# A change to a kernel

A Trainium2 kernel in raw Bass. Each change is traced through the code before it is run; then its result is given, and at the end why.

## The inputs

From the reference program:

~~~python
kernel_name = 'mk_seq_preln_d4_jaxref_r8_82fd76'
~~~

The reference program's inputs, by name, type and shape:

~~~text
L0_attn_x: float32 [2, 1024, 256]
L0_attn_Wq: float32 [256, 256]
L0_attn_bq: float32 [256]
L0_attn_Wk: float32 [256, 256]
L0_attn_bk: float32 [256]
L0_attn_Wv: float32 [256, 256]
L0_attn_bv: float32 [256]
L0_attn_Wo: float32 [256, 256]
L0_attn_bo: float32 [256]
L0_ffn_in_gamma: float32 [256]
L0_ffn_in_beta: float32 [256]
L0_ffn_agg_w: float32 [256, 256]
L0_ffn_agg_b: float32 [256]
L0_ffn_pn_gamma: float32 [256]
L0_ffn_pn_beta: float32 [256]
L0_ffn_d1_w: float32 [256, 1024]
L0_ffn_d1_b: float32 [1024]
L0_ffn_d2_w: float32 [1024, 256]
L0_ffn_d2_b: float32 [256]
L0_ffn_bc_w: float32 [256, 256]
L0_ffn_bc_b: float32 [256]
L0_ffn_gate_w: float32 [256, 256]
L0_ffn_gate_b: float32 [256]
L0_ffn_out_gamma: float32 [256]
L0_ffn_out_beta: float32 [256]
L1_attn_Wq: bfloat16 [4, 256, 256]
L1_attn_bq: bfloat16 [4, 256]
L1_attn_Wk: bfloat16 [4, 256, 256]
L1_attn_bk: bfloat16 [4, 256]
L1_attn_Wv: bfloat16 [4, 256, 256]
L1_attn_bv: bfloat16 [4, 256]
L1_attn_Wo: bfloat16 [4, 256, 256]
L1_attn_bo: bfloat16 [4, 256]
L1_ffn_w_norm: float32 [256]
L1_ffn_w_router: float32 [256, 32]
L1_ffn_w_gate: float32 [32, 256, 176]
L1_ffn_w_up: float32 [32, 256, 176]
L1_ffn_w_down: float32 [32, 176, 256]
L1_ffn_sw_gate: float32 [256, 704]
L1_ffn_sw_up: float32 [256, 704]
L1_ffn_sw_down: float32 [704, 256]
L1_ffn_w_shared_gate: float32 [256, 1]
L2_attn_ln_w: float32 [256]
L2_attn_ln_b: float32 [256]
L2_attn_in_proj_w: float32 [1288, 256]
L2_attn_dt_bias: float32 [8]
L2_attn_A_log: float32 [8]
L2_attn_Dp: float32 [8]
L2_attn_norm_w: float32 [512]
L2_attn_out_proj_w: float32 [256, 512]
L2_attn_fc1_w: float32 [1024, 256]
L2_attn_fc1_b: float32 [1024]
L2_attn_fc2_w: float32 [256, 1024]
L2_attn_fc2_b: float32 [256]
L2_ffn_gate_w: float32 [8, 256]
L2_ffn_expert_gate: float32 [8, 176, 256]
L2_ffn_expert_up: float32 [8, 176, 256]
L2_ffn_expert_down: float32 [8, 256, 176]
L2_ffn_shared_gate: float32 [352, 256]
L2_ffn_shared_up: float32 [352, 256]
L2_ffn_shared_down: float32 [256, 352]
L3_attn_w_qkvz: float32 [8192, 256]
L3_attn_w_ba: float32 [64, 256]
L3_attn_conv_w: float32 [6144, 1, 4]
L3_attn_A_log: float32 [32]
L3_attn_dt_bias: float32 [32]
L3_attn_norm_weight: float32 [64]
L3_attn_w_out: float32 [256, 2048]
L3_ffn_w_gate_up: float32 [2048, 256]
L3_ffn_w_proj: float32 [256, 1024]
~~~

## The kernel

This version passes the check below. Parts that the changes do not touch are left out, as marked.

~~~python
import numpy as np
from contextlib import ExitStack
import concourse.bass as bass
from concourse import mybir
FIRST_STAGE, LAST_STAGE = 0, 7
F32 = mybir.dt.float32
BF16 = mybir.dt.bfloat16
I32 = mybir.dt.int32
U32 = mybir.dt.uint32
ALU = mybir.AluOpType
ACT = mybir.ActivationFunctionType
AX = mybir.AxisListType
P = 128
B, S, H = 2, 1024, 256
T = B * S
NT = T // P
KC = H // P
BANK = 512
# ... lines 19 to 24 left out
        self.hT = sb("h_normT", [P, KC, T])
# ... lines 26 to 28 left out
        self.ps = es.enter_context(nc.psum_tensor("ps", [P, 8, BANK], F32))
# ... lines 30 to 84 left out
        h_ready, turned, copied = ph.sem("h"), ph.sem("turned"), ph.sem("copied")
# ... lines 86 to 124 left out
def attention0(core):
    nc, ps, hT, dram = core.nc, core.ps, core.hT, core.dram
    with Phase(core, "a0") as ph:
# ... lines 128 to 130 left out
        wo = ph.sb("wo", [P, HF0, PA0, H])
# ... lines 132 to 156 left out
        NPF = len(pairs) // HF0
# ... lines 158 to 160 left out
        NVW = NT // 2
        beside = {5 * n + 4: n for n in range(NPF + NVW)}
# ... lines 163 to 203 left out
            def project(n):
                f, i, c = pairs[n]
                bank = 2 * (n % 4) if f == 0 else 6
                if f == 0 and n >= 4:
                    pe.wait_ge(rotd, 2 * (n - 4) + 2)
                if f == 1:
                    pe.wait_ge(rotd, 2 * n)
                pe.wait_ge(wload1 if f else wload0, 16)
                for s in range(2):
                    for k in range(KC):
                        last = pe.matmul(ps[:, bank + s, :], wqk[:, f, k, 2 * c + s, :], hT[:, k, i * BANK:(i + 1) * BANK],
                                         start=(k == 0), stop=(k == KC - 1))
                last.then_inc(proj, 1)
# ... lines 217 to 285 left out
            def values(n):
                w, kt = rounds[n]
                f, b, qb, p = windows[w]
                c0 = first_col(w, kt)
                if kt == 0 and w >= 2:
                    pe.wait_ge(o_norm, w - 1)
                for s in range(4):
                    if s % 2 == 0:
                        pe.wait_ge(probs, 2 * n + s // 2 + 1)
                    head = 8 * f + 2 * s + p
                    last = pe.matmul(ps[strips(s), 6 + w % 2, c0:BANK], v[:, b * NQ + kt, head * VS:head * VS + VW],
                                     prob[:, (2 * n + s // 2) % 3, s % 2, c0:BANK], start=(kt == 0), stop=(kt == last_kt(w)),
                                     tile_position=(0, VW * s))
                    if s % 2:
                        last.then_inc(pv_done, 1)
# ... lines 301 to 370 left out
            def values(n):
                dve.wait_ge(vproj, n + 1)
                if n == 0:
                    dve.wait_ge(const2, 16 * 4)
                d = v[:, 2 * n:2 * n + 2, 0:NH0 * VS].rearrange("p t (h d) -> p t h d", d=VS)[:, :, :, 0:D0]
                for j in range(2):
                    last = dve.tensor_tensor(d[:, j], ps[:, 6 + n % 2, j * H:(j + 1) * H].rearrange("p (h d) -> p h d", d=D0),
                                             bv[:].rearrange("p (h d) -> p h d", d=D0), ALU.add)
                last.then_inc(v_done, 1)
# ... lines 380 to 411 left out
    wo = np.zeros((P, HF0, PA0, H), np.float32)
# ... lines 413 to 415 left out
        rows = slice(f * P, (f + 1) * P)
# ... lines 417 to 447 left out
def thought0(core):
    nc, ps, hT, dram = core.nc, core.ps, core.hT, core.dram
    with Phase(core, "f0") as ph:
# ... lines 451 to 469 left out
        HALF = NT // B
# ... lines 471 to 565 left out
        def _(dve):
# ... lines 567 to 616 left out
            def finish(b):
                tiles = range(b * HALF, (b + 1) * HALF)
# ... lines 619 to 667 left out
    nc, ps, hT, dram = core.nc, core.ps, core.hT, core.dram
# ... lines 669 to 870 left out
    ps, hT = core.ps, core.hT
    for b, tb in enumerate(blocks):
# ... lines 873 to 897 left out
def route1(core, rows_in, wv, gidx, sgu, sd, sgate, wgu, wd):
    nc, ps, hT, dram, x1 = core.nc, core.ps, core.hT, core.dram, core.h
    with Phase(core, "r1") as ph:
        wn, wr = ph.sb("wn", [P, H]), ph.sb("wr", [P, KC, E1 + 1])
        before, base = ph.sb("before", [P, P]), ph.sb("base", [P, E1])
# ... lines 903 to 923 left out
        HALF = NT // 2
# ... lines 925 to 1004 left out
        def _(dve):
# ... lines 1006 to 1047 left out
            rows = base[:].unsqueeze(1).broadcast_to([P, NT, E1])
# ... lines 1049 to 1079 left out
def expert_rows1(core, rows_in, rows_out, wgu, wd):
    nc, ps, dram = core.nc, core.ps, core.dram
    with Phase(core, "e1") as ph:
# ... lines 1083 to 1087 left out
        turned, xT_ready, gu, silu_ready, hid_ready, down, y_ready = (
            ph.sem(n) for n in ("turned", "xT", "gu", "silu", "hid", "down", "y"))
# ... lines 1090 to 1167 left out
    nc, ps = core.nc, core.ps
# ... lines 1169 to 1243 left out
def affine_norm2(core):
    nc, ps, dram, h = core.nc, core.ps, core.dram, core.h
    with Phase(core, "n2") as ph:
# ... lines 1247 to 1249 left out
        load, stat, aggr, std_ready, own_dve, x_h, centred, scaled, h_ready, turned, copied = (
# ... lines 1251 to 1302 left out
    nc, ps, hT, dram = core.nc, core.ps, core.hT, core.dram
# ... lines 1304 to 1312 left out
        upto, after = ph.sb("upto", [P, P]), ph.sb("after", [P, P])
# ... lines 1314 to 1574 left out
    nc, ps, hT, dram = core.nc, core.ps, core.hT, core.dram
# ... lines 1576 to 1649 left out
def experts2(core):
    nc, ps, hT, dram = core.nc, core.ps, core.hT, core.dram
    NTB = T // BANK
    with Phase(core, "e2") as ph:
# ... lines 1654 to 1660 left out
        rest, part = ph.sb("rest", [P, NT, E2]), ph.sb("part", [P, NT, E2], BF16)
        wT = ph.sb("wT", [P, T], BF16)
        silu, hid = ph.sb("silu", [P, 2, BANK]), ph.sb("hid", [P, 2, RC2, BANK])
        (load_r, load, const, logit, ex_in, ex_r, own_dve, w_r, turned, wT_r, gu, silu_r, wsp, hid_r, down, x_added) = (
            ph.sem(n) for n in ("load_r", "load", "const", "logit", "ex_in", "ex", "own_dve", "w", "turned", "wT", "gu", "silu", "wsp",
                                "hid", "down", "x"))
# ... lines 1667 to 1808 left out
NH3, DK3, CH3 = 32, 64, 64
PAIRS3 = NH3 // 2
TAPS3 = 4
NC3 = S // CH3
HALF = CH3
# ... lines 1814 to 1832 left out
def gates3(core, ct, beta, gl, eg, egr, gcs):
    nc, ps, hT, dram = core.nc, core.ps, core.hT, core.dram
    with Phase(core, "b3") as ph:
# ... lines 1836 to 1843 left out
        part = lambda n: ps[:, 0:B, 0:NC3 * 2 * PAIRS3].rearrange("p b (c w i) -> p b c w i", c=NC3, w=2)[:, :, :, n, :]
# ... lines 1845 to 1852 left out
        def _(pe):
# ... lines 1854 to 1867 left out
            for i, m in enumerate((UPTO, AFTER)):
                for a in range(2):
                    for h in range(2):
                        own, to = slice(64 * h, 64 * h + 64), (h + a) % 2
# ... lines 1872 to 1907 left out
def heads3(core, ct, beta, gl, eg, egr, gcs):
    nc, ps, hT, dram = core.nc, core.ps, core.hT, core.dram
    with Phase(core, "h3") as ph:
        w, wz, wo = ph.sb("w", [P, 3, KC, P]), ph.sb("wz", [P, KC, P]), ph.sb("wo", [P, H])
# ... lines 1912 to 1915 left out
        cv = ph.sb("cv", [P, 3, S])
        zs = ph.sb("zs", [P, 2, S])
        qsq = ph.sb("qsq", [P, 2, S])
        ka = [ph.sb(f"ka{n}", [P, NC3, 2, HALF]) for n in range(2)]
        vk = core.h[:].rearrange("p t n -> p (t n)").rearrange("p (b c a n) -> p b c a n", b=2, c=NC3, a=2)
        gm, dec, xT, mT, wc, u_, pT, st = (compact(n) for n in ("gm", "dec", "xT", "mT", "wc", "u", "pT", "st"))
        y, xx = ph.sb("y", [P, NC3, DB2]), ph.sb("xx", [P, 2, NC3, DB2])
        qe = [ph.sb(f"qe{b}", [P, NC3, HALF]) for b in range(2)]
        nT, sq = compact("nT"), compact("sq")
        o = ph.sb("o", [P, S])
        ssr, sse, rec, bep, kds, sqv = (ph.sb(n, [P, NC3]) for n in ("ssr", "sse", "rec", "bep", "kds", "sqv"))
# ... lines 1927 to 1935 left out
        names = ("load", "wkload", "wqload", "wvload", "wzload", "woload", "const", "proj", "ev", "pz", "zv", "cvd", "gmd", "trk", "trv", "ksqd", "own", "ssed",
                 "sqvr", "bepd", "kdd", "kev", "vev", "seg", "decd", "dbd", "egp", "egx", "qed", "qsqd", "kk", "ntd", "atd",
                 "ncd", "nqd", "ndd", "sub", "xmd", "xdd", "nx", "yd", "y4d", "xy", "xd", "tt", "xtx", "uwp", "wd", "ud", "wk", "mtd", "ptd",
                 "sp", "sd", "loc", "op", "od", "sqod", "sqa", "msp", "lnd", "rsd", "rz", "ond", "yp", "xa")
        (load, wkload, wqload, wvload, wzload, woload, const, proj, ev, pz, zv, cv_d, gm_d, trk, trv, ksq_d, own, sse_d,
         sqv_r, bep_d, kd_d, k_ev, v_ev, seg, dec_d, db_d, eg_p, egx, qe_d, qsq_d, kk, nt_d, at_d,
         nc_d, nq_d, nd_d, sub, xm_d, xd_d, nx, y_d, y4_d, xy, x_d, tt, xtx, uw_p, w_d, u_d, wk, mt_d, pt_d,
# ... lines 1943 to 1953 stand in the diff
        grp = lambda g: slice(GC3 * g, GC3 * (g + 1))
        half = lambda g: slice(BANK * g, BANK * (g + 1))
        quarter = lambda r: slice(32 * r, 32 * r + 32)
        side = lambda r: slice(32 * (r % 2), 32 * (r % 2) + 32)
# ... lines 1958 to 1960 left out
        parted = lambda v: v.rearrange("p (j a) n -> p a j n", a=2)
        each = lambda v: v.rearrange("p (j a) -> p a j", a=2)
        turned = lambda n: ps[:, n:n + 2, :].rearrange("p a (j n) -> p a j n", n=HALF)
# ... lines 1964 to 1968 left out
        by_parity = lambda v: each(v).unsqueeze(3).broadcast_to([P, 2, GC3, HALF])
        tap = lambda pr, kind, n: cw[:, at(pr), kind, n:n + 1].rearrange("p o n -> p (o n)")
        QSCALE = DK3 * 1e-3
# ... lines 1972 to 1985 left out
        def _(sp):
            def load_w(pr, kind):
                sp.dma_start(w[:, kind], dram["d3_w"][at(pr), :, kind].rearrange("o p k n -> (o p) k n")).then_inc((wkload, wqload, wvload)[kind], 16)
            def load_wz(pr):
# ... lines 1990 to 2023 stand in the diff
            def gates(f):
                n, pr, b = f
# ... lines 2026 to 2028 left out
            def scaled(f):
                n, pr, b = f
                for g in range(2):
                    pool.wait_ge(bep_d, n + 1)
                    pool.wait_ge(dec_d, 2 * n + 2)
                    pool.tensor_tensor(dec[:, grp(g), :], dec[:, grp(g), :], per_chunk(bep[:, grp(g)]), ALU.mult).then_inc(db_d, 1)
            def solve(f):
# ... lines 2036 to 2041 left out
                for k in range(DB3 - 1):
# ... lines 2043 to 2045 left out
                    part = tmp[:, 0:below * left].rearrange("p (i c) -> p i c", c=left)
# ... lines 2047 to 2056 left out
            def gated(t):
                n, pr, b = t
                for g in range(2):
                    pool.wait_ge(o_d, 2 * n + 2)
                    pool.wait_ge(zv, 2 * n + g + 1)
# ... lines 2062 to 2069 left out
            def start(f, p):
# ... lines 2071 to 2076 left out
                scaled(f)
                solve(f)
                sided(f)
                gates(p)
# ... lines 2081 to 2089 stand in the diff
                    gates(p)
            def end(t):
                squares(t)
# ... lines 2093 to 2095 left out
        def _(pe):
            pe.wait_ge(const, 3)
            def hold(sem, value):
                pe.wait_ge(sem, value)
                pe.nop(nofuse=True)
            def pair(out, lhsT, rhs, start=True, stop=True):
# ... lines 2102 to 2121 stand in the diff
                for k in range(KC):
# ... lines 2123 to 2141 stand in the diff
                for a in range(2):
                    pe.matmul(ps[:, A3 + a, :], identb[:], flat(notyet[:]), start=True, stop=False)
                for a in range(2):
                    for h in range(2):
                        to = cross(h, a)
                        last = pe.matmul(ps[rows(to), A3 + a, :], ct[rows(h), AFTER][:, rows(h)], parted(gm[rows(h)])[:, a], start=False,
                                         stop=True, tile_position=(64 * h, 64 * to))
                last.then_inc(seg, 1)
            def decay_upto(f):
                for g in range(2):
                    pe.matmul(ps[:, A3 + g, :], ct[:, SUM], flat(gm[:, grp(g), :]), start=True, stop=True).then_inc(eg_p, 1)
            def key_products(f, g):
                for c in range(GC3 * g, GC3 * (g + 1)):
                    for h in range(2):
                        to = cross(h, c)
                        last = pe.matmul(ps[rows(to), KK[g] + c % 2, c % GC3 // 2 * P:(c % GC3 // 2 + 1) * P], cv[rows(h), 0, c * CH3:(c + 1) * CH3],
                                         cv[rows(h), 0:2, c * CH3:(c + 1) * CH3], start=True, stop=True, tile_position=(64 * h, 64 * to))
                last.then_inc(kk, 1)
            def mean_square(t):
                n = t[0]
# ... lines 2162 to 2186 stand in the diff
            def inverse_above(f):
                hold(x_d, 2 * f[0] + 2)
                hold(y4_d, 2 * f[0] + 2)
                little(ABOVEB, lambda r, c: y[quarter(r), c, :], lambda r, c: xx[quarter(r), 1, c, :], ABOVE).then_inc(tt, 1)
# ... lines 2191 to 2197 stand in the diff
                decay(f)
                hold(cv_d, 6)
                hold(dec_d, 2)
                key_products(f, 0)
                hold(k_ev, 1)
# ... lines 2203 to 2219 stand in the diff
                inverse_above(f)
            def key_side(t, u, f):
                n, pr, b = u
                def values_and_keys(g):
                    for c in range(GC3 * g, GC3 * (g + 1)):
                        last = pair(lambda r: ps[r, UW[g] + c % 2, c % GC3 // 2 * P:(c % GC3 // 2 + 1) * P],
                                    lambda r: xT[r, c, :], lambda r: vk[r, b, c, :, :])
                    last.then_inc(uw_p, 1)
                def key_sums(g):
                    hold(w_d, 2 * n + g + 1)
                    hold(u_d, 2 * n + g + 1)
                    for c in range(GC3 * g, GC3 * (g + 1)):
                        for h in range(2):
                            to = cross(h, c)
# ... lines 2234 to 2245 stand in the diff
                hold(v_ev, n + 1)
                if t:
                    hold(s_d, (NC3 - 1) * n)
# ... lines 2249 to 2261 left out
                if f:
                    pe.wait_ge(at_d, 2 * f[0] + 1)
                    decay_upto(f)
                hold(mt_d, 2 * n + 2)
                hold(pt_d, 2 * n + 2)
# ... lines 2267 to 2326 stand in the diff
                        for h in range(2):
                            own = cross(h, c)
                            last = pe.matmul(ps[rows(h), D3 + c % 2, 0:HALF], ka[b][rows(own), c, 0, :], u_[rows(own), c, :],
# ... lines 2330 to 2355 left out
                res = lambda h, c: ps[rows(1 - h), C3 + c % 2, c // 2 * HALF:(c // 2 + 1) * HALF]
                if first == 0:
                    within(0)
                for c in range(first, last):
                    if c >= 1:
                        across(c)
# ... lines 2362 to 2368 stand in the diff
            def late(t, u, f, p):
                states(t, u, f, p, CUT, NC3)
            def end(t):
                n = t[0]
                pe.wait_ge(xa, 4 * n + 4)
# ... lines 2374 to 2381 stand in the diff
            start((0, 0, 0), (1, 0, 1))
            first_step = (None, (0, 0, 0), (1, 0, 1), (2, 1, 0))
            early(*first_step)
            late(*first_step)
            early((0, 0, 0), (1, 0, 1), (2, 1, 0), (3, 1, 1))
            with pe.Fori(0, PAIRS3 - 2) as i:
# ... lines 2388 to 2399 left out
        def _(act):
            act.wait_ge(load, 32)
            def projected(p, m):
                n, pr, b = p
                kind, tb = m // 2, m % 2
                act.wait_ge(proj, 6 * n + m + 1)
                src = ps[:, PROJ[m], :]
                if m == 2 and not (isinstance(n, int) and n == 0):
                    act.wait_ge(qe_d, 2 * n)
                    act.wait_ge(qsq_d, 2 * n)
                act.activation(raw[:, kind, half(tb)], src, ACT.Copy)
                act.activation(cv[:, kind, half(tb)], src, ACT.Copy, scale=tap(pr, kind, TAPS3 - 1)).then_inc(ev, 1)
            def gate_logits(u, tb):
                n, pr, b = u
                act.wait_ge(pz, 2 * n + tb + 1)
                act.activation(zs[:, b, half(tb)], ps[:, GATE[tb], :], ACT.Sigmoid).then_inc(zv, 1)
            def key_squares(f):
                n = f[0]
                act.wait_ge(trk, n + 1)
                act.activation(flat(ksq[:]), ps[:, B3:B3 + 2, :].rearrange("p a n -> p (a n)"), ACT.Square).then_inc(ksq_d, 1)
            def root_logs(f):
                act.wait_ge(sse_d, f[0] + 1)
                act.activation(sqv[:], sse[:], ACT.Ln).then_inc(sqv_r, 1)
            def roots(f):
                n = f[0]
                act.wait_ge(sqv_r, 2 * n + 1)
                act.activation(sqv[:], sqv[:], ACT.Exp, scale=0.5).then_inc(sqv_r, 1)
            def decays(f):
                n = f[0]
                act.wait_ge(seg, n + 1)
                for a in range(2):
                    act.activation(parted(dec)[:, a], ps[:, A3 + a, :].rearrange("p (j n) -> p j n", n=HALF), ACT.Exp).then_inc(dec_d, 1)
            def decays_upto(f):
                n, pr, b = f
# ... lines 2434 to 2446 stand in the diff
                for r in range(4):
                    act.activation(y[quarter(r), :, :], nT[quarter(r), :, side(r)], ACT.Copy).then_inc(nc_d, 1)
            def logs(t):
                n = t[0]
                for g in range(2):
                    act.wait_ge(ms_p, 2 * n + g + 1)
                    act.activation(flat(rs[:, grp(g), :]), ps[:, MEAN[g], :], ACT.Ln, bias=ct[:, EPSO]).then_inc(lnd, 1)
            def norms(t):
                n = t[0]
                for g in range(2):
                    act.wait_ge(lnd, 2 * n + g + 1)
                    act.activation(flat(rs[:, grp(g), :]), flat(rs[:, grp(g), :]), ACT.Exp, scale=-0.5).then_inc(rs_d, 1)
            def inverse_pieces(f):
                n = f[0]
                act.wait_ge(nx, 2 * n + 2)
                for r in (1, 3):
                    act.activation(y[quarter(r), :, :], small(BELOWB)[quarter(r)], ACT.Copy).then_inc(y4_d, 1)
                act.wait_ge(x_d, 2 * n + 2)
                for r in range(4):
                    act.activation(xT[quarter(r), :, side(r)], xx[quarter(r), 1, :, :], ACT.Copy).then_inc(xtx, 1)
                act.preload_act_table(ACT.Exp)
                act.wait_ge(tt, n + 1)
                for r in (0, 2):
                    act.activation(xT[quarter(r), :, DB2:HALF], small(ABOVEB)[quarter(r)], ACT.Copy, scale=-1.0).then_inc(xtx, 1)
            def start(f, p):
                for m in range(6):
                    projected(f, m)
                key_squares(f)
                decays(f)
                compacted(f)
# ... lines 2477 to 2483 stand in the diff
            def step(t, u, f, p):
                n, pr, b = u
                def parts(g):
                    act.wait_ge(uw_p, 2 * n + g + 1)
                    act.activation(parted(wc[:, grp(g), :]), wide(UW[g])[:, :, :, 1, :], ACT.Copy).then_inc(w_d, 1)
                    act.activation(parted(u_[:, grp(g), :]), wide(UW[g])[:, :, :, 0, :], ACT.Copy).then_inc(u_d, 1)
# ... lines 2490 to 2497 stand in the diff
                    act.wait_ge(wk, 2 * n + g + 1)
                    act.activation(parted(mT[:, grp(g), :]), wide(UW[g])[:, :, :, 0, :], ACT.Copy).then_inc(mt_d, 1)
# ... lines 2500 to 2502 left out
                if p:
                    projected(p, 0)
                    projected(p, 1)
# ... lines 2506 to 2508 left out
                    logs(t)
                if f:
# ... lines 2511 to 2523 stand in the diff
            def outputs(t, u):
                n = u[0]
                chunks = lambda v, a: v.rearrange("p (j a n) -> p a j n", a=2, n=CH3)[:, a]
                for a in range(2):
                    act.wait_ge(o_p, NC3 * n + NC3 - 1 + a)
                    if t and a == 0:
                        act.wait_ge(y_p, 4 * t[0] + 4)
                    src = ps[:, C3 + a, :].rearrange("p (j n) -> p j n", n=CH3)
                    act.activation(chunks(o[:], a), src, ACT.Copy).then_inc(o_d, 1)
                    act.activation(chunks(sqo, a), src, ACT.Square).then_inc(sqo_d, 1)
# ... lines 2534 to 2538 left out
        def _(dve):
            LINKS = 3
            dve.wait_ge(load, 32)
            def convolve(p, e):
                n, pr, b = p
                kind, back = e // 3, e % 3 + 1
                dve.wait_ge(ev, 6 * n + 2 * kind + 2)
                if back >= 2:
                    dve.wait_ge(cv_d, 9 * n + e)
                d = cv[:, kind, back:S]
                dve.scalar_tensor_tensor(out=d, in0=raw[:, kind, 0:S - back], scalar=tap(pr, kind, TAPS3 - 1 - back), in1=d,
                                         op0=ALU.mult, op1=ALU.add).then_inc(cv_d, 1)
            def keys(f):
# ... lines 2552 to 2561 left out
                dve.tensor_tensor(parted(ka[b][:, :, 0, :]), turned(B3), by_parity(kds[:]), ALU.mult).then_inc(kd_d, 1)
                dve.tensor_tensor(parted(vk[:, b, :, 1, :]), turned(B3), by_parity(scal(eg, pr, b)), ALU.mult).then_inc(k_ev, 1)
            def values(f):
# ... lines 2565 to 2571 stand in the diff
                dve.wait_ge(kk, 2 * n + g + 1)
                dve.wait_ge(db_d, 2 * n + g + 1)
                dve.tensor_tensor(parted(nT[:, grp(g), :]), src[:, :, :, 0, :], parted(dec[:, grp(g), :]), ALU.mult).then_inc(nt_d, 1)
                dve.tensor_tensor(parted(ka[b][:, grp(g), 1, :]), src[:, :, :, 1, :], parted(dec[:, grp(g), :]), ALU.mult).then_inc(at_d, 1)
# ... lines 2576 to 2586 left out
            def decayed_queries(f):
                n, pr, b = f
                for g in range(2):
                    dve.wait_ge(cv_d, 9 * n + 6)
                    dve.wait_ge(egx, 2 * n + g + 1)
                    dve.tensor_tensor(flat(qe[b][:, grp(g), :]), flat(qe[b][:, grp(g), :]), cv[:, 1, half(g)], ALU.mult).then_inc(qe_d, 1)
# ... lines 2593 to 2601 left out
            def add(t, k):
                n, pr, b = t
                dve.wait_ge(y_p, 4 * n + k + 1)
                xs = core.x[:, NQ * b + 2 * k:NQ * b + 2 * k + 2, :]
                dve.tensor_tensor(xs, ps[:, POUT[k], :].rearrange("p (t n) -> p t n", t=2), xs, ALU.add).then_inc(xa, 1)
            def masked(f):
                dve.wait_ge(nx, 2 * f[0] + 1)
                dve.tensor_tensor(y[:], small(YB), ct[:, MLO].unsqueeze(1).broadcast_to([P, NC3, DB2]), ALU.mult).then_inc(y_d, 1)
            def refined(f, k):
                dve.wait_ge(xy, 2 * f[0] + k + 1)
                dve.tensor_tensor(xx[:, k], xx[:, k], small((ZB, ZTB)[k]), ALU.subtract).then_inc(x_d, 1)
            def start(f, p):
                dve.sem_inc(xa, 4)
# ... lines 2615 to 2623 left out
                for e in range(6):
                    convolve(p, e)
# ... lines 2626 to 2628 left out
                for k in range(2):
                    refined(f, k)
# ... lines 2631 to 2636 stand in the diff
                    dve.wait_ge(mt_d, 2 * n + g + 1)
                    dve.wait_ge(qe_d, 2 * n + g + 1)
                    dve.tensor_tensor(parted(pT[:, grp(g), :]), wide(UW[g])[:, :, :, 1, :], parted(qe[b][:, grp(g), :]), ALU.add).then_inc(pt_d, 1)
                    if f and g == 0:
                        decayed(f, 1)
                for q in range(NC3 - 1):
                    dve.wait_ge(s_p, (NC3 - 1) * n + q + 1)
                    if q == 0:
                        last = dve.tensor_copy(st[:, 1, :], ps[:, D3, 0:HALF])
                    else:
# ... lines 2647 to 2680 stand in the diff
                for k in range(4):
                    add(t, k)
            run(dve, start, step, end)
def layout_attention3(a):
    g = lambda n: a["L3_attn_" + n]
    w = g("w_qkvz").reshape(PAIRS3, 2, 4, DK3, H)[:, :, [1, 0, 2, 3]]
# ... lines 2687 to 2718 left out
class Quantize3:
# ... lines 2720 to 2723 left out
        self.w, self.hi, self.lo = (ph.sb(f"t3_{n}", [P, WQ3], BF16) for n in ("w", "hi", "lo"))
        self.mean, self.thr = ph.sb("t3_mean", [P, WQ3 // GRP3]), ph.sb("t3_thr", [P, WQ3 // GRP3])
        self.scale = ph.sb("t3_scale", [P, WQ3 // GRP3], BF16)
# ... lines 2727 to 2729 left out
    def transfers(self, sp):
        piece = lambda ap, i: ap[:, bass.ds(i * WQ3, WQ3)]
# ... lines 2732 to 2742 left out
    def quantize(self, dve, i):
        raw, w, hi, lo, mean, scale, thr = self.raw, self.w, self.hi, self.lo, self.mean, self.scale, self.thr
# ... lines 2745 to 2770 left out
def turn3(core, wgu, wp, hp):
    nc, ps = core.nc, core.ps
    NG = NGU3 * H
    PIECES = 3
    with Phase(core, "q3") as ph:
        hi = ph.sb("hi", [P, W3], BF16)
        identb = ph.sb("identb", [P, P], BF16)
        loads = [ph.sem(f"load{i}") for i in range(PIECES)]
        idb, turned, copied, split = (ph.sem(n) for n in ("idb", "turned", "copied", "split"))
# ... lines 2780 to 2783 left out
        def _(sp):
            for i, load in enumerate(loads):
                piece = slice(i * W3 // PIECES, (i + 1) * W3 // PIECES)
# ... lines 2787 to 2801 left out
        def _(pe):
            pe.wait_ge(idb, 1)
            NU = len(turns) // 4
            for u in range(NU):
# ... lines 2806 to 2809 left out
                for j in range(4):
                    kind, i, k = turns[4 * u + j]
# ... lines 2812 to 2815 left out
        def _(act):
            for u in range(len(turns) // 4):
                kind, i, k = turns[4 * u]
# ... lines 2819 to 2825 left out
def mlp3(core, wgu, wp, hp):
    nc, ps = core.nc, core.ps
    NTB = T // BANK
    with Phase(core, "g3") as ph:
# ... lines 2830 to 2835 left out
        def _(pe):
            for tb in range(NTB + 1):
                if tb < NTB:
                    for m in range(MC3):
# ... lines 2840 to 2842 left out
                        for s in range(2):
                            for i in range(KC * PARTS3):
                                k, part = i // PARTS3, i % PARTS3
# ... lines 2846 to 2868 left out
        def _(act):
# ... lines 2870 to 2875 left out
            def root(q):
                act.wait_ge(ssum, q + 1)
                act.activation(std[:, 4 * q:4 * q + 4], ps[:, 4, 0:4], ACT.Sqrt, bias=core.eps[:, 2:3],
                               scale=1.0 / HID3).then_inc(std_r, 1)
# ... lines 2880 to 2911 left out
def layout_ternary3(a):
    rows = lambda w: w.reshape(-1, P, w.shape[1]).transpose(1, 0, 2).reshape(P, -1)
# ... lines 2914 to 2945 left out
~~~

## The check

Each version is built for the chip and then run in the instruction-level simulator with its race detector on. The run must end, and the outputs must be finite and agree with the reference within bounds. A version can fail by a data race, a semaphore race, a deadlock, NaN or inf, wrong values, a read of memory that it has not written, or a refusal by the build. The simulator fills memory that was never written with NaN and refuses most reads of bytes that still belong to an earlier tile.

## Change 1, to the kernel above

~~~diff
--- before.py
+++ after.py
@@ -1943,11 +1943,12 @@
          s_p, s_d, loc, o_p, o_d, sqo_d, sqa, ms_p, lnd, rs_d, rz, on_d, y_p, xa) = (ph.sem(n) for n in names)
         block = ph.block()
         A3, B3, C3, D3 = 0, 2, 4, 6
-        PROJ = (B3, B3 + 1, A3, A3 + 1, A3, A3 + 1)
+        GC4 = NC3 // KC
+        PROJ = (B3, B3 + 1, A3, A3 + 1, B3 + 1, B3)
         GATE = (B3, B3)
-        YB, ZB, ZTB, BELOWB, ABOVEB = B3 + 1, A3 + 1, A3, A3 + 1, D3 + 1
+        YB, ZB, ZTB, BELOWB, ABOVEB = B3, A3 + 1, B3 + 1, A3 + 1, D3 + 1
         MEAN = (A3, A3 + 1)
-        POUT = (B3, B3 + 1, A3, B3 + 1)
+        POUT = (B3 + 1, B3 + 1, A3, A3)
         UW = (D3, C3)
         KK = (A3, B3)
         rows = lambda h: slice(64 * h, 64 * h + 64)
@@ -1990,34 +1991,35 @@
                 sp.dma_start(wz[:], dram["d3_w"][at(pr), :, 3].rearrange("o p k n -> (o p) k n")).then_inc(wzload, 16)
             def load_wo(pr):
                 sp.dma_start(wo[:], dram["d3_wo"][at(pr)].rearrange("o p n -> (o p) n")).then_inc(woload, 16)
-            def after_kinds(p):
+            def after_kind(p, kind):
                 n, pr, b = p
-                for kind in range(3):
-                    sp.wait_ge(proj, 6 * n + 2 * kind + 2)
-                    load_w(pr + 1, kind)
+                sp.wait_ge(proj, 6 * n + 2 * kind + 2)
+                load_w(pr + 1, kind)
             def start(f, p):
                 sp.dma_start(cw[:], dram["d3_cw"]).then_inc(load, 16)
                 sp.dma_start(nw[:], dram["d3_nw"]).then_inc(load, 16)
                 for kind in range(3):
                     load_w(0, kind)
                 load_wz(0)
-                after_kinds(p)
+                for kind in range(3):
+                    after_kind(p, kind)
             def step(t, u, f, p):
                 n, pr, b = u
-                if b == 0 and t:
-                    if p:
-                        sp.wait_ge(proj, 6 * p[0] + 2)
-                    else:
-                        sp.wait_ge(pz, 4 * pr)
-                    load_wz(pr)
                 if b == 1:
                     if p:
                         sp.wait_ge(proj, 6 * p[0] + 1)
                     else:
                         sp.wait_ge(y_p, 8 * pr)
                     load_wo(pr)
-                    if p and not (isinstance(pr, int) and pr == PAIRS3 - 2):
-                        after_kinds(p)
+                    more = p and not (isinstance(pr, int) and pr == PAIRS3 - 2)
+                    if more:
+                        after_kind(p, 0)
+                        after_kind(p, 1)
+                    if f:
+                        sp.wait_ge(pz, 4 * pr + 4)
+                        load_wz(pr + 1)
+                    if more:
+                        after_kind(p, 2)
             run(sp, start, step, lambda t: None)
         @block.gpsimd
         def _(pool):
@@ -2081,9 +2083,11 @@
             def step(t, u, f, p):
                 if t:
                     squares(t)
+                if f:
+                    scaled(f)
+                if t:
                     gated(t)
                 if f:
-                    scaled(f)
                     solve(f)
                     sided(f)
                 if p:
@@ -2102,20 +2106,26 @@
                 for h in range(2):
                     last = pe.matmul(out(rows(h)), lhsT(rows(h)), rhs(rows(h)), start=start, stop=stop, tile_position=(64 * h, 64 * h))
                 return last
-            def little(n, lhsT, rhs, tiles):
+            def little(n, lhsT, rhs, tiles, beside=None):
                 for c in range(NC3):
+                    if beside and c % GC4 == 0:
+                        beside(c // GC4)
                     for r, to in tiles:
                         last = pe.matmul(ps[quarter(to), n, c * DB2:(c + 1) * DB2], lhsT(r, c), rhs(r, c), start=True, stop=True,
                                          tile_position=(32 * r, 32 * to))
                 return last
-            def project(p, m):
+            def part(p, m, k):
                 n, pr, b = p
                 kind, tb = m // 2, m % 2
-                pe.wait_ge((wkload, wqload, wvload)[kind], 16 * pr + 16)
+                if k == 0:
+                    pe.wait_ge((wkload, wqload, wvload)[kind], 16 * pr + 16)
+                last = pe.matmul(ps[:, PROJ[m], :], w[:, kind, k, :], hT[:, k, b * S + tb * BANK:b * S + (tb + 1) * BANK],
+                                 start=(k == 0), stop=(k == KC - 1))
+                if k == KC - 1:
+                    last.then_inc(proj, 1)
+            def project(p, m):
                 for k in range(KC):
-                    last = pe.matmul(ps[:, PROJ[m], :], w[:, kind, k, :], hT[:, k, b * S + tb * BANK:b * S + (tb + 1) * BANK],
-                                     start=(k == 0), stop=(k == KC - 1))
-                last.then_inc(proj, 1)
+                    part(p, m, k)
             def project_z(u, tb):
                 n, pr, b = u
                 pe.wait_ge(wzload, 16 * pr + 16)
@@ -2123,19 +2133,19 @@
                     last = pe.matmul(ps[:, GATE[tb], :], wz[:, k, :], hT[:, k, b * S + tb * BANK:b * S + (tb + 1) * BANK],
                                      start=(k == 0), stop=(k == KC - 1))
                 last.then_inc(pz, 1)
-            def turn(kind):
+            def turn(kind, bank):
                 for c in range(NC3):
                     for h in range(2):
                         to = cross(h, c)
-                        last = pe.matmul(ps[rows(to), B3 + c % 2, c // 2 * HALF:(c // 2 + 1) * HALF], cv[rows(h), kind, c * CH3:(c + 1) * CH3],
+                        last = pe.matmul(ps[rows(to), bank + c % 2, c // 2 * HALF:(c // 2 + 1) * HALF], cv[rows(h), kind, c * CH3:(c + 1) * CH3],
                                          ct[rows(h), I64], start=True, stop=True, tile_position=(64 * h, 64 * to))
                 return last
             def turn_keys(f):
                 hold(cv_d, 9 * f[0] + 3)
-                turn(0).then_inc(trk, 1)
+                turn(0, B3).then_inc(trk, 1)
             def turn_values(f):
                 hold(cv_d, 9 * f[0] + 9)
-                turn(2).then_inc(trv, 1)
+                turn(2, A3).then_inc(trv, 1)
             def decay(f):
                 n = f[0]
                 hold(gm_d, 2 * n + 2)
@@ -2162,25 +2172,29 @@
                 for g in range(2):
                     pe.wait_ge(sqa, 2 * n + g + 1)
                     pe.matmul(ps[:, MEAN[g], :], ct[:, BLK], sqo[:, half(g)], start=True, stop=True).then_inc(ms_p, 1)
+            def out_part(t, k, j):
+                n, pr, b = t
+                if j == 0:
+                    pe.wait_ge(woload, 16 * pr + 16)
+                    pe.wait_ge(on_d, 2 * n + k // 2 + 1)
+                tile = 2 * k + j
+                last = pe.matmul(ps[:, POUT[k], j * H:(j + 1) * H], o[:, tile * P:(tile + 1) * P], wo[:], start=True, stop=True)
+                if j == 1:
+                    last.then_inc(y_p, 1)
             def project_out(t, k):
-                n, pr, b = t
-                pe.wait_ge(woload, 16 * pr + 16)
-                pe.wait_ge(on_d, 2 * n + k // 2 + 1)
                 for j in range(2):
-                    tile = 2 * k + j
-                    last = pe.matmul(ps[:, POUT[k], j * H:(j + 1) * H], o[:, tile * P:(tile + 1) * P], wo[:], start=True, stop=True)
-                last.then_inc(y_p, 1)
-            DIAGONAL = [(r, r) for r in range(4)]
+                    out_part(t, k, j)
+            DIAGONAL, FIRST = [(r, r) for r in range(4)], [(0, 0), (2, 2)]
             BELOW, ABOVE = [(0, 1), (2, 3)], [(1, 0), (3, 2)]
-            def inverse_y(f):
+            def inverse_y(f, beside=None):
                 hold(xd_d, 2 * f[0] + 1)
-                little(YB, lambda r, c: nT[quarter(r), c, side(r)], lambda r, c: xx[quarter(r), 0, c, :], DIAGONAL).then_inc(nx, 1)
-            def inverse_z(f):
+                little(YB, lambda r, c: nT[quarter(r), c, side(r)], lambda r, c: xx[quarter(r), 0, c, :], DIAGONAL, beside).then_inc(nx, 1)
+            def inverse_z(f, beside=None):
                 hold(y_d, f[0] + 1)
                 hold(xd_d, 2 * f[0] + 2)
-                little(ZB, lambda r, c: xx[quarter(r), 1, c, :], lambda r, c: y[quarter(r), c, :], DIAGONAL).then_inc(xy, 1)
-            def inverse_zt(f):
-                little(ZTB, lambda r, c: y[quarter(r), c, :], lambda r, c: xx[quarter(r), 1, c, :], DIAGONAL).then_inc(xy, 1)
+                little(ZB, lambda r, c: xx[quarter(r), 1, c, :], lambda r, c: y[quarter(r), c, :], FIRST, beside).then_inc(xy, 1)
+            def inverse_zt(f, beside=None):
+                little(ZTB, lambda r, c: y[quarter(r), c, :], lambda r, c: xx[quarter(r), 1, c, :], DIAGONAL, beside).then_inc(xy, 1)
             def inverse_below(f):
                 hold(x_d, 2 * f[0] + 1)
                 little(BELOWB, lambda r, c: nT[quarter(r), c, side(r + 1)], lambda r, c: xx[quarter(r), 0, c, :], BELOW).then_inc(nx, 1)
@@ -2191,7 +2205,7 @@
             def start(f, p):
                 for m in range(6):
                     if m in (4, 5):
-                        pe.wait_ge(ev, m - 1)
+                        pe.wait_ge(ev, 2 if m == 4 else 1)
                     project(f, m)
                 hold(ev, 6)
                 turn_keys(f)
@@ -2203,17 +2217,17 @@
                 key_products(f, 1)
                 hold(at_d, 1)
                 decay_upto(f)
-                hold(at_d, 2)
+                hold(egx, 2)
                 turn_values(f)
-                hold(v_ev, 1)
-                pe.wait_ge(egx, 2)
+                pe.wait_ge(at_d, 2)
                 for m in range(6):
+                    if m == 2:
+                        pe.wait_ge(v_ev, 1)
                     if m in (4, 5):
-                        pe.wait_ge(ev, 6 + m - 1)
+                        pe.wait_ge(ev, 8 if m == 4 else 7)
                     project(p, m)
-                pe.wait_ge(ev, 8)
+                hold(ev, 12)
                 inverse_y(f)
-                hold(ev, 12)
                 inverse_z(f)
                 inverse_zt(f)
                 inverse_below(f)
@@ -2234,12 +2248,13 @@
                             last = pe.matmul(ps[rows(to), UW[g] + c % 2, c % GC3 // 2 * P:(c % GC3 // 2 + 1) * P], wc[rows(h), c, :],
                                              ka[b][rows(h), c, :, :], start=True, stop=True, tile_position=(64 * h, 64 * to))
                     last.then_inc(wk, 1)
+                if f:
+                    hold(ev, 6 * f[0] + 6)
+                    hold(x_d, 2 * n + 2)
+                    turn_keys(f)
                 if t:
                     hold(xa, 4 * n)
-                    hold(zv, 2 * n)
                 if f:
-                    turn_keys(f)
-                    hold(x_d, 2 * n + 2)
                     hold(y4_d, 2 * n + 2)
                     decay(f)
                 hold(xtx, 6 * n + 6)
@@ -2267,60 +2282,60 @@
             def states(t, u, f, p, first, last):
                 n, pr, b = u
                 def beside(c):
-                    if p and c in (0, 1):
-                        if c == 0:
-                            pe.wait_ge(at_d, 2 * f[0] + 2)
-                        project(p, c)
+                    if c == 0 and p:
+                        pe.wait_ge(at_d, 2 * f[0] + 2)
+                        project(p, 0)
+                    if c == 1 and p:
+                        project(p, 1)
                     if c == 2 and t:
                         pe.wait_ge(egx, 2 * n + 4 if f else 2 * n + 2)
                         mean_square(t)
-                    if c == 3 and f:
+                    if c == 3:
                         if p:
-                            hold(ev, 6 * p[0] + 2)
-                        else:
-                            hold(at_d, 2 * f[0] + 2)
-                        turn_values(f)
-                    if p and c in (4, 5):
+                            pe.wait_ge(ev, 6 * p[0] + 1)
+                        elif f:
+                            pe.wait_ge(at_d, 2 * f[0] + 2)
+                        project_z(u, 0)
+                    if c in (4, 5) and p:
                         if t:
                             pe.wait_ge(lnd, 2 * t[0] + c - 3)
                         else:
                             pe.wait_ge(egx, 2 * f[0] + 2)
                         project(p, c - 2)
-                    if t and c in (6, 7):
-                        if f:
-                            pe.wait_ge(v_ev, f[0] + 1)
-                        project_out(t, c - 6)
-                    if p and c in (8, 9):
-                        pe.wait_ge(ev, 6 * p[0] + c - 5)
-                        project(p, c - 4)
-                    if c == 10:
-                        if t:
-                            pe.wait_ge(xa, 4 * n + 1)
-                        else:
-                            pe.wait_ge(v_ev, f[0] + 1)
-                        project_z(u, 0)
-                    if c == 11:
-                        if f:
-                            hold(xa, 4 * n + 2) if t else hold(v_ev, f[0] + 1)
-                            inverse_y(f)
-                        if t:
-                            pe.wait_ge(ev, 6 * p[0] + 5) if p else pe.wait_ge(lnd, 2 * t[0] + 1)
-                            project_out(t, 2)
-                    if c == 12:
-                        if f:
-                            hold(ev, 6 * p[0] + 6) if p else hold(lnd, 2 * t[0] + 2)
-                            inverse_z(f)
+                    if c == 6 and t:
+                        if p:
+                            pe.wait_ge(ev, 6 * p[0] + 2)
+                        project_out(t, 0)
+                    if c == 7:
                         pe.wait_ge(zv, 2 * n + 1)
                         project_z(u, 1)
+                    if c == 8 and t:
+                        pe.wait_ge(xa, 4 * n + 1)
+                        project_out(t, 1)
+                    if c == 9 and f:
+                        hold(ev, 6 * p[0] + 4) if p else hold(lnd, 2 * t[0] + 2)
+                        turn_values(f)
+                    if c == 10 and f:
+                        if p:
+                            pe.wait_ge(xa, 4 * n + 2) if t else pe.wait_ge(ev, 6 * p[0] + 2)
+                        hold(zv, 2 * n + 2)
+                        inverse_y(f, (lambda k: part(p, 4, k)) if p else None)
+                    if c == 11 and t:
+                        pe.wait_ge(v_ev, f[0] + 1) if f else pe.wait_ge(lnd, 2 * t[0] + 2)
+                        project_out(t, 2)
+                    if c == 12 and f:
+                        hold(v_ev, f[0] + 1)
+                        inverse_z(f, (lambda k: part(p, 5, k)) if p else None)
                     if c == 13:
+                        if t:
+                            pe.wait_ge(xa, 4 * n + 3)
                         if f:
-                            hold(xa, 4 * n + 3) if t else hold(ev, 6 * p[0] + 5)
-                            inverse_zt(f)
-                            inverse_below(f)
-                        if t:
-                            pe.wait_ge(xa, 4 * n + 2)
+                            hold(ev, 6 * p[0] + 5) if p else hold(xa, 4 * n + 2)
+                            inverse_zt(f, (lambda k: out_part(t, 3, k // 2) if k % 2 else None) if t else None)
+                        elif t:
                             project_out(t, 3)
                     if c == 14 and f:
+                        inverse_below(f)
                         inverse_above(f)
                 def within(c):
                     if c < NC3 - 1:
@@ -2362,7 +2377,7 @@
                     if c < NC3 - 1:
                         within(c + 1)
                     beside(c)
-            CUT = 10
+            CUT = 8
             def early(t, u, f, p):
                 key_side(t, u, f)
                 states(t, u, f, p, 0, CUT)
@@ -2374,8 +2389,12 @@
                 pe.wait_ge(zv, 2 * n + 2)
                 mean_square(t)
                 for k in range(4):
-                    if k >= 2:
-                        pe.wait_ge(lnd, 2 * n + 2) if k == 2 else pe.wait_ge(xa, 4 * n + 6)
+                    if k == 1:
+                        pe.wait_ge(xa, 4 * n + 5)
+                    if k == 2:
+                        pe.wait_ge(lnd, 2 * n + 2)
+                    if k == 3:
+                        pe.wait_ge(xa, 4 * n + 7)
                     project_out(t, k)
                 pe.wait_ge(xa, 4 * UNITS3 + 4)
             last = PAIRS3 - 1
@@ -2434,13 +2453,12 @@
                 for g in range(2):
                     act.wait_ge(eg_p, 2 * n + g + 1)
                     act.activation(flat(qe[b][:, grp(g), :]), ps[:, A3 + g, :], ACT.Exp).then_inc(egx, 1)
-            def query_squares(f, t=None):
+            def query_squares(f, h, t=None):
                 n, pr, b = f
                 if t:
                     act.wait_ge(sqa, 2 * t[0] + 2)
                 act.wait_ge(cv_d, 9 * n + 6)
-                for h in range(2):
-                    act.activation(qsq[rows(1 - h), b, :], cv[rows(h), 1, :], ACT.Square, scale=QSCALE).then_inc(qsq_d, 1)
+                act.activation(qsq[rows(1 - h), b, :], cv[rows(h), 1, :], ACT.Square, scale=QSCALE).then_inc(qsq_d, 1)
             def compacted(f):
                 n, pr, b = f
                 act.wait_ge(nt_d, 2 * n + 2)
@@ -2477,7 +2495,8 @@
                 decays_upto(f)
                 root_logs(f)
                 roots(f)
-                query_squares(f)
+                for h in range(2):
+                    query_squares(f, h)
                 for m in range(6):
                     projected(p, m)
                 inverse_pieces(f)
@@ -2490,8 +2509,10 @@
                 if f:
                     key_squares(f)
                     decays(f)
-                parts(0)
-                parts(1)
+                for g in range(2):
+                    parts(g)
+                    if f:
+                        query_squares(f, g, t)
                 if f:
                     act.wait_ge(sse_d, f[0] + 1)
                 for g in range(2):
@@ -2511,13 +2532,14 @@
                     roots(f)
                 if t:
                     norms(t)
-                if f:
-                    query_squares(f, t)
+                gate_logits(u, 0)
                 if p:
-                    for m in range(2, 6):
-                        projected(p, m)
-                for tb in range(2):
-                    gate_logits(u, tb)
+                    projected(p, 2)
+                    projected(p, 3)
+                gate_logits(u, 1)
+                if p:
+                    projected(p, 4)
+                    projected(p, 5)
                 if f:
                     inverse_pieces(f)
                 outputs(t, u)
@@ -2565,7 +2587,7 @@
                 n, pr, b = f
                 dve.wait_ge(trv, n + 1)
                 dve.wait_ge(sqv_r, 2 * n + 2)
-                dve.tensor_tensor(parted(vk[:, b, :, 0, :]), turned(B3), by_parity(sqv[:]), ALU.mult).then_inc(v_ev, 1)
+                dve.tensor_tensor(parted(vk[:, b, :, 0, :]), turned(A3), by_parity(sqv[:]), ALU.mult).then_inc(v_ev, 1)
             def decayed(f, g):
                 n, pr, b = f
                 src = wide(KK[g])
@@ -2631,6 +2653,7 @@
             def step(t, u, f, p):
                 n, pr, b = u
                 if f:
+                    convolve(f, 6)
                     keys(f)
                     decayed(f, 0)
                 for g in range(2):
@@ -2647,34 +2670,33 @@
                         last = dve.scalar_tensor_tensor(out=st[:, q + 1, :], in0=st[:, q, :], scalar=scal(gcs, pr, b)[:, q:q + 1],
                                                         in1=ps[:, D3 + q % 2, 0:HALF], op0=ALU.mult, op1=ALU.add)
                     last.then_inc(s_d, 1)
-                    if f and q in (0, 2, 3):
-                        convolve(f, {0: 6, 2: 7, 3: 8}[q])
-                    if f and q == 1:
+                    if f and q == 0:
                         diagonals(f)
                         gather(f)
-                    if f and q == 4:
+                    if f and q == 1:
                         decayed_queries(f)
-                    if f and q == 5:
-                        values(f)
+                    if f and q in (2, 3):
+                        convolve(f, q + 5)
                     if t and q == 5:
                         gate(t, 0)
-                    if t and q in (7, 8):
-                        add(t, q - 7)
-                    if t and q == 8:
+                    if t and q in (7, 9):
+                        add(t, (q - 7) // 2)
+                    if t and q == 9:
                         gate(t, 1)
                     if f and q == 10:
                         for k in range(2):
                             scatter(f, k)
+                        values(f)
                     if f and q == 11:
                         masked(f)
                     if t and q == 12:
                         add(t, 2)
-                    if f and q in (12, 13):
-                        refined(f, q - 12)
+                    if f and q in (13, 14):
+                        refined(f, q - 13)
                     if t and q == 14:
                         add(t, 3)
-                    if p and q in (6, 7, 9, 11, 13, 14):
-                        convolve(p, (6, 7, 9, 11, 13, 14).index(q))
+                    if p and q in (4, 6, 8, 11, 12, 14):
+                        convolve(p, (4, 6, 8, 11, 12, 14).index(q))
             def end(t):
                 for g in range(2):
                     gate(t, g)
~~~

### Trace

1. Inventory, in diff order.
- Bank table: `GC4 = NC3 // KC` is new. PROJ[4] and PROJ[5] move to banks 3 and 2, YB to 2, ZTB to 3, and POUT becomes (3, 3, 0, 0).
- SP: `after_kinds` is split into `after_kind`; the wz load moves to b == 1 (proj, pz, wzload).
- Pool: `scaled` moves ahead of `gated`.
- PE helpers: `little` gains `beside`; `project` splits into `part`, and `project_out` into `out_part`; `turn` takes a bank; `inverse_z` uses FIRST.
- PE `start`, `key_side`, the `states` schedule, `CUT` 10 to 8, and `end`: new waits and a new order.
- ACT: `query_squares` goes one half at a time, and the gate logits are interleaved with the projections.
- DVE: `values` reads A3; `convolve(f, 6)` comes first in the step; the q schedule is reordered.

2. Does start overwrite a bank that still has a reader? For f, m=0..3 fill banks 2, 3, 0, 1. m=4 goes to bank 3 after `ev` 2 (m=1 was read), and m=5 goes to bank 2 after `ev` 1. `hold(ev, 6)` precedes `turn_keys` into 2 and 3. `turn_values` now writes 0 and 1 after `hold(egx, 2)`, so both decay_upto banks have been read. `pe.wait_ge(at_d, 2)` frees 2 and 3 for p's m=0,1, and `pe.wait_ge(v_ev, 1)` frees 0 and 1 for m=2,3. m=4 waits for ev 8 and m=5 for ev 7. These waits close the question for the projections and the turns. The middle of DVE `start` is left out; the old PE `hold(v_ev, 1)` came before any projection of p, so `values` already had to precede p's convolutions.

3. FIRST = [(0, 0), (2, 2)] writes only quarters 0 and 2 of ZB (bank 1), while `refined(f, 0)` subtracts `small(ZB)` on all 128 partitions. Do quarters 1 and 3 matter? They hold finite leftovers of `turn_values`, already written and ordered before. `xx[.., 0, ..]` is then read only by `inverse_below`, with BELOW = [(0, 1), (2, 3)], so r = 0, 2. `inverse_above` and the `xT` copies use index 1. `inverse_below` writes quarters 1 and 3 only after `hold(x_d, 2 * f[0] + 1)`. The garbage is never consumed.

4. Step banks, full case with t=0, u=1, f=2, p=3.
- c=0: bank 2, after at_d. c=1: bank 3. c=3: `project_z` into bank 2, after ev 6p+1.
- c=4,5: banks 0 and 1, after lnd, so the mean banks are read.
- c=6: output 0 into bank 3, after ev 6p+2. c=7: bank 2, after zv. c=8: bank 3, after xa 4n+1.
- c=9: `turn_values` into 0 and 1, after ev 6p+4.
- c=10: Y into bank 2, after zv 2n+2; part 4 into bank 3, after xa 4n+2.
- c=11: output 2 into bank 0, after v_ev.
- c=12: Z into bank 1; part 5 into bank 2, after `hold(y_d, ...)` inside `inverse_z`.
- c=13: ZT into bank 3, after ev 6p+5; output 3 into bank 0, after xa 4n+3.
Each reuse has its wait. The interleaved matmuls target a different bank from the little ones, so `start=True` does not clear the other group's written bits: the Trainium skill's PSUM page limits that clearing to one bank.

5. Do the callbacks issue every piece? NC3 = 1024 // 64 = 16 and KC = 256 // 128 = 2, so GC4 = 8. `if beside and c % GC4 == 0` fires at c=0 with k=0 and at c=8 with k=1, and nowhere else. For `part(p, 4, k)`, k=0 starts the group and k=1 == KC - 1 stops it and increments proj. The same holds for part 5. Projections are complete.

6. The third callback is `lambda k: out_part(t, 3, k // 2) if k % 2 else None`. k=0 gives None. k=1 gives `out_part(t, 3, 0)`. Reaching j=1 would need k=3, which never occurs with two calls. So `out_part(t, 3, 1)` is never issued whenever f and t both exist. In `out_part`, `if j == 1: last.then_inc(y_p, 1)` is the sole increment, so tile 7's product and its y_p increment are both missing.

7. Is the missing increment waited for? In the first step with t = (0, 0, 0), outputs 0, 1 and 2 raise y_p to 3. DVE at q=14 runs `add(t, 3)`, which does `dve.wait_ge(y_p, 4 * n + k + 1)`, that is 4. ACT `outputs` has `act.wait_ge(y_p, 4 * t[0] + 4)`, also 4, so o_d stops too. DVE's `start` set xa to 4 and three adds make it 7.

8. Can PE go on and supply y_p later? It finishes this step's matmuls if the waits allow, then enters the step with u=2. `hold(s_d, (NC3 - 1) * n)` is 30; the q=14 increment of s_d comes before the add, so that can pass. Next, `hold(x_d, 2 * n + 2)` is served by `refined` at q=13 and 14, issued on DVE before or after `add(t, 3)`: in the printed order `if t and q == 14: add(t, 3)` follows `refined`, so it passes. `turn_keys` needs cv_d 9·3+3 = 30, from p's convolution e=2 at q=8. Then `hold(xa, 4 * n)` needs 8 and has 7. Only `add(t, 3)` can supply it, and that waits for y_p 4. PE's next y_p increment lies behind this hold. The circle is closed on every schedule.

9. Remaining places. In `end`, `project_out` calls both halves; xa 4n+5 and 4n+7 match its adds. The `elif t` branch at c=13 is complete too. SP's wz reload waits for pz 4·pr+4, both units' gate projections. The Pool swap only needs bep_d and dec_d earlier; both come from ACT and DVE work ahead of this step's outputs. `query_squares` still makes two qsq_d increments per unit. `convolve(f, 6)` needs ev 6f+6, produced in the previous step.

10. Ranking: the bank moves and the partial Z product close. The output-3 callback loses its second half with certainty, and the first step that has both t and f leaves DVE and ACT waiting for y_p = 4 with 3 posted, while PE waits for xa = 8 with 7. The missing output tile would also give wrong values, but the run cannot get that far. The forecast is a deadlock.

Verdict before the run: it deadlocks (chance of passing: 3 in 100).

### Result

The version deadlocked.

~~~text
DeadlockException: Deadlock detected!
simulate(): machine quiescent with 9 timeline(s) still parked — deadlock:
  Core 0: PE waits for DVE, DVE waits for PE.
  The program has branches, so an instruction said to be still to come may never run.
  Core 0: PE is stuck at I-16235 (EventSemaphore, just after kernel.py:2140): h3_xa (Sem165) is 7 and must be >= 8. DVE I-19817 (TensorTensor, kernel.py:2628) adds 1 on each pass of its loop, and DVE is stuck in that loop at I-19947; 23 more instructions would add to it.
  Core 0: DVE is stuck at I-19947 (TensorTensor, kernel.py:2628): h3_yp (Sem164) is 3 and must be >= 4. PE I-15751 (Matmult, kernel.py:2181) adds 1 on each pass of its loop, and PE is stuck in that loop at I-16235; 18 more instructions would add to it.
  Core 0: SP is stuck at I-22021 (FusedRegOps, just before kernel.py:1993): h3_proj (Sem107) is 24 and must be >= 31. PE I-15889 (Matmult, kernel.py:2122) adds 1 on each pass of its loop, and PE is stuck in that loop at I-16235; 13 more instructions would add to it.
  Core 0: ACT is stuck at I-19039 (Activation, kernel.py:2554): h3_yp (Sem164) is 3 and must be >= 4. PE I-15751 (Matmult, kernel.py:2181) adds 1 on each pass of its loop, and PE is stuck in that loop at I-16235; 18 more instructions would add t
~~~

## Trying a fix

Steps 6 to 8 found this fault: DVE at `h3_yp` 3 of 4 and PE at `h3_xa` 7 of 8 are its two waits; ACT's line, cut at the end, is the same y_p. A repair must issue `out_part(t, 3, 1)`.

~~~diff
--- before.py
+++ after.py
@@ -2332,5 +2332,5 @@
                         if f:
                             hold(ev, 6 * p[0] + 5) if p else hold(xa, 4 * n + 2)
-                            inverse_zt(f, (lambda k: out_part(t, 3, k // 2) if k % 2 else None) if t else None)
+                            inverse_zt(f, (lambda k: out_part(t, 3, k)) if t else None)
                         elif t:
                             project_out(t, 3)
~~~

The two callbacks now pass k=0 and k=1, so both halves of output 3 are issued and y_p reaches 4; `add(t, 3)` then raises xa to 8. The halves use bank 0, freed by xa 4n+3, beside ZT in bank 3. The remaining risk is a race in later steps that the deadlock hid, above all among the moved banks and left-out lines; the printed waits make it small. Chance of passing: 91 in 100.

The patched version passed the check.

The run confirms that both halves of output 3 are now issued and that every later step runs to its end with agreeing outputs; the patched version was not run on a chip. The patch cures the fault, since the missing product is computed as well as counted. It adds no wait and gives up no part of the change: the halves still run beside `inverse_zt`. The other two callbacks printed are complete.

## Why change 1 failed

A wait for a count passes only if enough increments are issued, and `out_part` posts an output's increment only from its last piece, `j == 1`. This comes from the code. Before the change `project_out` ran both values of j in its own loop, so no callback count could drop one. A chip would hang too, not run: the Trainium skill's page on debugging hangs lists unsatisfiable semaphore waits as a cause.

The trace in hindsight. The forecast was right. Step 6 decided it, on the count made in step 5; steps 7 and 8 predicted the counts that the message reports.

Step 3 is false for `start`: "They hold finite leftovers of `turn_values`". There, `project(p, 3)` overwrites bank 1 before `inverse_z(f)`, so quarters 1 and 3 hold that projection. The sentence holds in the steps, and the conclusion about unused quarters stands.

Step 8 has the order of the holds wrong: in `key_side`, `hold(s_d, (NC3 - 1) * n)` stands after `hold(xa, 4 * n)`, so PE does not reach it in that step. The circle does not depend on it.

Step 9's claim on where `bep_d` comes from rests on left-out lines, and so, in part, does step 3's claim that only `inverse_below` then reads `xx[.., 0, ..]`. Step 2 could only infer the middle of DVE `start`, from the old `hold(v_ev, 1)`. The patched version keeps the Pool order, the partial Z product and the bank moves, which settles those doubts for the check.

To carry over. When work is split into callbacks fired from another loop, list every index the loop delivers and run each callback over it. One callback can be complete at a given count while another never reaches the piece that carries its semaphore increment.
